# A change to a kernel

A Trainium2 kernel in raw Bass for eight cores. Each change is traced through the code before it is run; then its result is given, and at the end why.

## The inputs

From the reference program:

~~~python
kernel_name = 'mk_seq_postln_d1_jaxref_1024_6555d8'
def setup_inputs(seed: int = 0):
    np.random.seed(seed)
    _w = jnp.asarray
    def _L0_attn_setup():
        import jax, jax.numpy as jnp
        import numpy as np
        B, S, D, H = (2, 2048, 1024, 16)
        HD = D // H
        key = jax.random.key(seed)
        k1, k2, k3 = jax.random.split(key, 3)
        x = jax.random.normal(k1, (B, S, D), dtype=jnp.float32)
        c_attn_kernel = 0.02 * jax.random.normal(k2, (3 * D, D), dtype=jnp.float32)
        c_attn_bias = jnp.zeros((3 * D,), dtype=jnp.float32)
        c_proj_kernel = 0.02 * jax.random.normal(k3, (D, D), dtype=jnp.float32)
        c_proj_bias = jnp.zeros((D,), dtype=jnp.float32)
        return {'hidden_states': x, 'c_attn_kernel': c_attn_kernel, 'c_attn_bias': c_attn_bias, 'c_proj_kernel': c_proj_kernel, 'c_proj_bias': c_proj_bias}
    _L0_attn_in = _L0_attn_setup()
    def _L0_ffn_setup():
        import jax, jax.numpy as jnp
        import numpy as np
        N_EMBD = 1024
        N_STATE = 4096
        key = jax.random.key(seed)
        k_x, k_w1, k_b1, k_w2, k_b2 = jax.random.split(key, 5)
        x = jax.random.normal(k_x, (4, 2048, N_EMBD), dtype=jnp.float32)
        w1 = jax.random.normal(k_w1, (N_EMBD, N_STATE), dtype=jnp.float32) * (1.0 / np.sqrt(N_EMBD))
        b1 = jax.random.normal(k_b1, (N_STATE,), dtype=jnp.float32) * 0.02
        w2 = jax.random.normal(k_w2, (N_STATE, N_EMBD), dtype=jnp.float32) * (1.0 / np.sqrt(N_STATE))
        b2 = jax.random.normal(k_b2, (N_EMBD,), dtype=jnp.float32) * 0.02
        return {'x': x, 'w1': w1, 'b1': b1, 'w2': w2, 'b2': b2}
    _L0_ffn_in = _L0_ffn_setup()
    _d = {
        "L0_attn_hidden_states": _L0_attn_in["hidden_states"],
        "L0_attn_c_attn_kernel": _L0_attn_in["c_attn_kernel"],
        "L0_attn_c_attn_bias": _L0_attn_in["c_attn_bias"],
        "L0_attn_c_proj_kernel": _L0_attn_in["c_proj_kernel"],
        "L0_attn_c_proj_bias": _L0_attn_in["c_proj_bias"],
        "L0_ffn_w1": _L0_ffn_in["w1"],
        "L0_ffn_b1": _L0_ffn_in["b1"],
        "L0_ffn_w2": _L0_ffn_in["w2"],
        "L0_ffn_b2": _L0_ffn_in["b2"],
    }
    _x0 = _d["L0_attn_hidden_states"]
    _d["L0_attn_hidden_states"] = jax.random.normal(jax.random.fold_in(jax.random.key(seed), 1), (8, 4096, 1024), dtype=_x0.dtype)
    del _x0
    return _d
~~~

## The kernel

This version passes the check below. Parts that the changes do not touch are left out, as marked.

~~~python
import numpy as np
import ml_dtypes
from collections import deque
import concourse.bass as bass
import concourse.mybir as mybir
from concourse.bass_utils import run_bass_kernel_spmd
F32 = mybir.dt.float32
BF16 = mybir.dt.bfloat16
AF = mybir.ActivationFunctionType
ALU = mybir.AluOpType
AX = mybir.AxisListType
S = 4096
D = 1024
FF = 4096
NPAIR = 8
NG = 8
QB = 512
NKT = 32
TB = 256
NP = 7
NB = S // TB
EPS = 1e-5
HB = 2 * S + 32 * 260
HALF = 12
REST = 20
HA = 128 * HALF
LATE = 5
# ... lines 28 to 34 left out
UNITS = [(p, g, j) for p, g in BLOCKS for j in range(4 * g + 3)]
NU = len(UNITS)
ROUNDS = 2 * NB
XR = 5
# ... lines 39 to 44 left out
class Plan:
    def __init__(self):
        self.steps = []
        self.count = {}
        self.at = {}
        self.start_of = {}
        self.end_of = {}
        for i, (p, g, j) in enumerate(UNITS):
            if j == 0:
                self.start_of[p, g] = i
            self.end_of[p] = i
        self.late = self.start_of[LATE, 0]
        self.wa_next = 0
# ... lines 58 to 63 stand in the diff
        self.bank_free = [None, None]
        self.bank_next = 0
        self.bank_open = [False, False]
        self.sq_next = 0
# ... lines 68 to 70 left out
        self.wqk_done = {}
        self.wv_done = {}
# ... lines 73 to 84 left out
        self.loaded_at = {}
# ... lines 86 to 89 left out
        self.x2b_free = [None, None]
# ... lines 91 to 95 left out
    def tick(self, sem, *event, by=1):
        self.count[sem] = self.count.get(sem, 0) + by
        self.at[event] = (sem, self.count[sem])
    def step(self, *what):
        self.steps.append(what)
    def load(self, sem, *event):
        self.tick(sem, *event, by=16)
# ... lines 103 to 117 left out
    def bank(self, opens=False):
        i = self.bank_next
        if self.bank_open[i]:
            i = 1 - i
        self.bank_next = 1 - i
        self.bank_open[i] = opens
        return i
# ... lines 125 to 216 left out
    def qk_pairs(self, p, g):
        def part(n):
            def go():
                if n == 0:
                    self.bank_open[0] = self.bank_open[1] = True
                self.step("qkp", p, g, n, tuple(self.bank_free))
                if n == 7:
                    self.tick("bank_full", "qkh", p, g)
                if n == 15:
                    self.tick("bank_full", "qkf", p, g)
                    for qi in range(2):
                        self.tick("bank_out", "qk", p, qi, g)
                        self.bank_free[qi] = ("qk", p, qi, g)
                    for qi in range(2):
                        self.tick("squared", "sq", p, qi, g)
                    self.step("qkp_out", p, g, tuple(self.sq_free))
                    self.wqk_done[p] = ("qkf", p, g)
                    self.bank_open[0] = self.bank_open[1] = False
                    if g == NG - 1 and p + 2 < NPAIR:
                        self.load(f"wqk{p % 2}", "wqk", p + 2)
                        self.step("load_wqk", p + 2)
                    self.ready = self.now + 2
                return n == 7
            return go
        return self.paired(1.0, part)
    def norm_pair(self, p, g):
        def go():
            for qi in range(2):
                self.tick("bank_full", "sum", p, qi, g)
                self.step("sum", p, qi, g, qi, qi, self.bank_free[qi])
                self.sq_free[qi] = ("sum", p, qi, g)
                self.tick("bank_out", "max", p, qi, g)
                self.bank_free[qi] = ("max", p, qi, g)
            self.bound(p, g)
            self.ready = self.now + 2
        self.heads.add(go)
        return [(3.0, go)]
    def v_pairs(self, vp, a):
        def part(n):
            def go():
                if n == 0:
                    self.bank_open[0] = self.bank_open[1] = True
                self.step("vpp", vp, a, n, tuple(self.bank_free))
                if n == 7:
                    self.tick("bank_full", "vh", vp, a)
                if n == 15:
                    self.tick("bank_full", "vf", vp, a)
                    for b in range(2):
                        self.tick("bank_out", "v", vp, a + b)
                        self.bank_free[b] = ("v", vp, a + b)
                    self.wv_done[vp] = ("vf", vp, a)
                    self.bank_open[0] = self.bank_open[1] = False
                    if a == NKT - 2 and vp < 2:
                        self.load(f"wv{vp % 2}", "wv", vp + 2)
                        self.step("load_wv", vp + 2)
                    self.ready = self.now + 1
                return n == 7
            return go
        return self.paired(0.5, part)
    def add(self, steps, need, free):
        self.fill.extend((c, go, need, free) for c, go in steps)
    def defer(self, units, do):
        self.later.append((self.now + units, do))
# ... lines 280 to 283 left out
    def run_fill(self, i, upto=None):
# ... lines 285 to 296 left out
        while self.fill:
            c, go, need, free = self.fill[0]
# ... lines 299 to 333 left out
    def turn(self, k):
# ... lines 335 to 340 left out
        def stored():
            self.load(f"at{k % 4}", "attn", k)
            self.step("store_at", k)
        def there():
            self.turned_g = g
            self.next_at()
# ... lines 347 to 355 stand in the diff
        self.tick("scores", "scores", i)
        self.alternate[1] = True
    def exp(self, i):
# ... lines 359 to 365 left out
    def attention(self):
# ... lines 367 to 373 left out
        self.add(work, start_of[1, 0], 0)
        self.add(tail, start_of[1, 0], 2)
        tail, last_need, free = [], 0, start_of[1, 0]
        for need, (work, nxt) in early:
            if tail:
                self.add(work[:4] + tail, last_need, free)
                self.add(work[4:], need, free)
            else:
                self.add(work, need, free)
# ... lines 383 to 403 stand in the diff
            self.unit_starts(i)
            self.run_halves()
            if i + 1 < NU:
# ... lines 407 to 417 left out
            waiting.append(i)
            hold = 3 if UNITS[waiting[0]][2] == 0 and i + 1 < NU else 2
# ... lines 420 to 438 left out
        while self.turns:
            self.turn(self.turns.popleft()[1])
        self.run_later()
# ... lines 442 to 464 stand in the diff
        after.update({self.end_of[6] + 2 + 9 * c: 6 + c for c in range(3)})
        if i in after:
            self.load_wb(i)
    def load_wa(self, i, gap):
        c = self.wa_next
        if c in (0, 8) or i >= self.wa_at[c - 1] + gap:
            self.wa_next = c + 1
            self.wa_at[c] = i
            self.load(f"wa_{c}", "wa", c)
# ... lines 474 to 479 left out
    def load_x(self, m):
        n, c = divmod(m, 2)
        self.load(f"xr{m % XR}", "xr", n, c)
        self.step("load_x", n, c)
# ... lines 484 to 486 left out
        self.loaded_at[n] = self.now
# ... lines 488 to 493 left out
    def bias(self, n, c):
        self.tick("pooled", "bias", n, c)
        self.step("bias", n, c)
    def norm(self, n, c):
        for what in ("stats", "stats", "mean", "var"):
            self.tick("normed", what, n, c)
        self.tick("pooled", "rstd", n, c)
        self.tick("normed", "shift", n, c)
# ... lines 502 to 518 stand in the diff
        self.step("store", n, c)
        if m + XR < 2 * ROUNDS:
            if self.inside_attention:
                self.defer(5, lambda: self.load_x(m + XR))
            else:
                self.load_x(m + XR)
    def store_x2T(self, n):
        self.load(f"sx{at_place(n)}", "sx", n)
        self.step("store_x2T", n)
    def inside(self):
# ... lines 529 to 543 stand in the diff
        def part(k):
            def go():
                if k == 0:
                    self.bank_open[0] = self.bank_open[1] = True
                self.step("in_proj", n, c, k, tuple(self.bank_free))
                if k == 7:
                    self.tick("bank_full", "projh", n, c)
                if k == 15:
                    self.tick("bank_full", "projf", n, c)
                    for oh in range(2):
                        self.tick("bank_out", "y", n, c, oh)
                        self.bank_free[oh] = ("y", n, c, oh)
                    self.step("in_proj_out", n, c)
                    self.norm1(n, c)
                    self.bank_open[0] = self.bank_open[1] = False
                    self.ready = self.now + 2
                    if c == 1:
                        self.done_at["proj", n] = self.now
                        self.at_free[n] = ("projf", n, 1)
                        self.next_at()
                return k == 7
            return go
        return self.paired(1.0, part)
    def in_turn(self, n):
        out = []
        for c in range(2):
            def go(c=c):
                u = self.bank()
                self.tick("bank_full", "xturned", n, c)
                self.step("xturn", n, c, 4 + u, self.bank_free[u], self.x2t_free.get(n - 1), n - 1)
                self.x2b_free[c] = ("xturned", n, c)
                self.tick("bank_out", "x2T", n, c)
                self.bank_free[u] = ("x2T", n, c)
                if c == 1:
                    self.store_x2T(n)
                self.ready = self.now + 1
            self.heads.add(go)
            out.append((2.0, go))
        return out
    def in_f1(self, n):
        def go():
            for hc in range(HALF):
                self.step("in_f1", n, hc, self.bank_free[hc % 2])
                self.tick("f1_full", "f1", n, hc)
                self.tick("gelu", "gelu", n, hc)
                self.bank_free[hc % 2] = ("gelu", n, hc)
            self.x2t_free[n] = ("f1", n, HALF - 1)
            self.burst = 2
            return True
        self.heads.add(go)
        return [(0.0, go)]
    def in_f2(self, n, c):
        def part(k):
            def go():
                if k == 0:
                    self.bank_open[0] = self.bank_open[1] = True
                self.step("in_f2", n, c, k, tuple(self.bank_free))
                if k == HALF - 1:
                    self.tick("bank_full", "f2h", n, c)
                if k == 2 * HALF - 1:
                    self.tick("bank_full", "f2f", n, c)
                    for oh in range(2):
                        self.tick("bank_out", "acc", n, c, oh)
                        self.bank_free[oh] = ("acc", n, c, oh)
                    self.step("in_f2_out", n, c)
                    self.bank_open[0] = self.bank_open[1] = False
                    self.ready = self.now + 2
                    self.store(n, c)
                    if c == 1:
                        self.bias(n + 2, 0)
                        self.bias(n + 2, 1)
                return k == HALF - 1
            return go
        out = [(1.0, part(k)) for k in range(2 * HALF)]
        self.heads.add(out[0][1])
        return out
# ... lines 620 to 659 left out
        n, hc = BEHIND[ui]
# ... lines 661 to 672 left out
    def finish(self, n):
# ... lines 674 to 682 left out
    def ffn(self):
# ... lines 684 to 690 left out
        for ui, (n, hc) in enumerate(BEHIND):
            last = hidden(n) - 1
# ... lines 693 to 714 left out
            if hc == last:
                steps = self.proj_steps(n + 2) if n + 2 < NB else []
# ... lines 717 to 739 left out
class Queue:
# ... lines 741 to 745 left out
    def wait_ge(self, sem, value):
        if self.passed.get(sem, 0) >= value:
            return
        self.passed[sem] = value
        if not self.on_instruction:
            self.eng.wait_ge(sem, value)
            return
        if self.next and self.next[0] is not sem:
            self.eng.wait_ge(*self.next)
        self.next = (sem, value)
# ... lines 756 to 760 left out
def build_nc():
    nc = bass.Bass("TRN2", target_bir_lowering=False)
    def din(name, shape):
        return nc.dram_tensor(name, shape, F32, kind="ExternalInput").ap()
# ... lines 765 to 768 left out
    wp_d = din("wp", [D, D])
    w1_d = din("w1", [D, FF])
    w2_d = din("w2", [FF, D])
# ... lines 772 to 780 left out
    idb_d = nc.inline_tensor(np.eye(128, dtype=np.float32).astype(ml_dtypes.bfloat16), "idb")
# ... lines 782 to 785 left out
    idb = sb("idb_s", 128, BF16)
# ... lines 787 to 792 left out
    lnst = sb("lnst", 256, F32)
    cexp = sb("cexp", 4, F32)
    rden = sb("rden", 32, F32)
    bvb = sb("bvb", D, F32)
    bigA = sb("xT", 8 * S, BF16)
# ... lines 798 to 800 left out
    bigC = sb("work", 19968, BF16)
# ... lines 802 to 811 left out
    def cut(cols):
        a = bigC[:, c_at[0] : c_at[0] + cols]
# ... lines 814 to 816 left out
    pbuf = [cut(1024) for _ in range(NP)]
    attN = [cut(512) for _ in range(3)]
    attC = [cut(512) for _ in range(4)]
    sq = [cut(512) for _ in range(2)]
    both = c_at[0]
# ... lines 822 to 834 stand in the diff
    w1b += [va[1][:, 2560 * i : 2560 * i + 2560] for i in range(3)]
    w1b += [third[:, 2560 * i : 2560 * i + 2560] for i in range(3)]
    w2b = [bigB[:, 2048 * i : 2048 * i + 2048] for i in range(4)]
# ... lines 838 to 850 stand in the diff
        return PS[:, 512 * i : 512 * i + 512]
    plan = Plan()
    steps = plan.steps
    sems = {name: nc.alloc_semaphore("s_" + name) for name in plan.count}
    def at(*event):
        name, value = plan.at[event]
        return sems[name], value
    t, v, sc, gp, sy = nc.tensor, nc.vector, nc.scalar, nc.gpsimd, nc.sync
    end_values = ("values", NU - 1)
    def rows(n, c):
        return xbuf[(2 * n + c) % XR]
    def tensor_program():
        pe = Queue(t, True)
        def two_tiles(lhs0, rhs0, out0, lhs1, rhs1, out1, start, stop):
            x = t.matmul(out0, lhs0, rhs0, start=start, stop=stop, skip_group_check=True)
            y = t.matmul(out1, lhs1, rhs1, start=start, stop=stop, skip_group_check=True)
            return x, y
# ... lines 868 to 909 left out
        def half(i, swap, first, acc_free):
# ... lines 911 to 920 left out
            for jt, a0, q0 in tiles(g, j):
                for c in range(q0 // 128, 4):
                    for r in range(2):
                        h = r ^ swap
                        o = 130 * NKT * (p % 2) + 130 * jt + 65 * h
                        rows = slice(64 * r, 64 * r + 64)
# ... lines 927 to 933 left out
        for kind, *a in steps:
# ... lines 935 to 960 left out
            elif kind == "v":
                vp, ta, h, u, free = a
                if h == 0:
                    pe.wait_ge(*at(*free))
                    pe.wait_ge(*at("wv", vp))
# ... lines 966 to 971 left out
            elif kind == "qkp":
                p, g, n, free = a
                turned, fc = divmod(n, 8)
# ... lines 975 to 985 left out
                m, last = two_tiles(w[0:64, o0 : o0 + 128], xT[0:64, xs], bank(4 + qi0),
                                    w[64:128, o1 : o1 + 128], xT[64:128, xs], bank(4 + qi1), n == 0, n == 15)
                pe(m)
                if n in (7, 15):
                    last.then_inc(sems["bank_full"], 1)
            elif kind == "vpp":
                vp, ta, n, free = a
                turned, fc = divmod(n, 8)
                if n == 0:
                    pe.wait_ge(*at(*free[0]))
                    pe.wait_ge(*at(*free[1]))
                    pe.wait_ge(*at("wv", vp))
                    pe.wait_ge(*at("x", ta // 4) if ta > 3 else at("x", 0, 6))
                if n == 8:
                    pe.wait_ge(*at("vh", vp, ta))
                u0, u1 = (1, 0) if turned else (0, 1)
# ... lines 1002 to 1004 left out
                m, last = two_tiles(xT[0:64, c0 : c0 + 128], w[0:64, ws], bank(4 + u0)[:, 0:256],
# ... lines 1006 to 1008 left out
                if n in (7, 15):
                    last.then_inc(sems["bank_full"], 1)
            elif kind == "turn":
                k, u, free = a
                pb = bank(4 + u).bitcast(BF16)
                pe.wait_ge(*at("idb"))
# ... lines 1015 to 1019 left out
            elif kind == "between":
                pe.wait_ge(*at(*a[0]))
                pe(t.matmul(bank(4)[:, 0:128], ones, idb, start=True, stop=True))
            elif kind == "in_proj":
                n, c, k, free = a
                turned, f = divmod(k, 8)
                if k == 0:
                    pe.wait_ge(*at("wp"))
                    pe.wait_ge(*at("ar", n))
                    pe.wait_ge(*at(*free[0]))
                    pe.wait_ge(*at(*free[1]))
                if k == 8:
# ... lines 1032 to 1040 stand in the diff
            elif kind == "in_f1":
                n, hc, free = a
                if n == 0 and hc == 0:
                    for f in range(8):
                        pe.wait_ge(*at("wa", f))
                pe.wait_ge(*at("x2T", n, 1))
                pe.wait_ge(*at(*free))
                for f in range(8):
                    m = pe(t.matmul(bank(4 + hc % 2)[:, 0:TB], w1[0][f][:, 128 * hc : 128 * hc + 128], x2T[0][:, f, :],
                                    start=f == 0, stop=f == 7))
                m.then_inc(sems["f1_full"], 1)
# ... lines 1052 to 1059 stand in the diff
                if not turned and c == 0:
                    pe.wait_ge(*at("gelu", n, hc))
                if k == HALF:
# ... lines 1063 to 1069 stand in the diff
                pe(m)
                if k in (HALF - 1, 2 * HALF - 1):
                    last.then_inc(sems["bank_full"], 1)
            elif kind == "proj":
                n, c, oh, k, u, free = a
                if k == 0:
# ... lines 1076 to 1082 stand in the diff
                n, c, u, free, _, _ = a
                pb = bank(u).bitcast(BF16)
                pe.wait_ge(*at(*free))
# ... lines 1086 to 1092 stand in the diff
                n, hc = BEHIND[ui]
                if n == NB and hc == 0:
                    for f in range(8):
                        pe.wait_ge(*at("wb", wb_of[1, f]))
                pe.wait_ge(*at("x2T", n, 1))
                pe.wait_ge(*at(*free))
                for f in range(8):
                    m = pe(t.matmul(bank(4 + ui % 2)[:, 0:TB], w1[n // NB][f][:, 128 * hc : 128 * hc + 128],
                                    x2T[at_place(n)][:, f, :], start=f == 0, stop=f == 7))
                m.then_inc(sems["f1_full"], 1)
            elif kind == "f2":
                ui, = a
                n, hc = BEHIND[ui]
# ... lines 1106 to 1112 stand in the diff
                        pe.wait_ge(*at("exp", NU - 2 + c))
                    elif hc == 0:
                        pe.wait_ge(*at("acc", n - 1, c, oh))
                    m = pe(t.matmul(bank(k), hbuf[ui % 4][:, 128 * c : 128 * c + 128], w[:, 512 * oh : 512 * oh + 512],
                                    start=hc == 0, stop=hc == hidden(n) - 1))
                m.then_inc(sems["f2_done"], 1)
    def scalar_program():
        act = Queue(sc, True)
        for kind, *a in steps:
            if kind == "exp":
# ... lines 1123 to 1129 left out
                act(sc.activation(pb, ps, AF.Exp, bias=cb[:, 8 * p + g : 8 * p + g + 1], scale=0.125)).then_inc(
# ... lines 1131 to 1137 left out
            elif kind == "in_f1":
                n, hc, _ = a
# ... lines 1140 to 1142 left out
                act(sc.activation(h_in[hc], bank(4 + hc % 2)[:, 0:TB], AF.Gelu, bias=b1[:, hc : hc + 1])).then_inc(sems["gelu"], 1)
            elif kind == "f1":
                ui, _ = a
# ... lines 1146 to 1148 left out
                act(sc.activation(hbuf[ui % 4], bank(4 + ui % 2)[:, 0:TB], AF.Gelu, bias=b1[:, row : row + 1])).then_inc(
                    sems["gelu"], 1)
    def vector_program():
        dve = Queue(v, True)
        def set_up():
# ... lines 1154 to 1156 left out
            v.memset(cexp, -0.5).then_inc(sems["set"], 1)
            v.memset(sq[0], 0.0).then_inc(sems["set"], 1)
        def qk_out(p, qi, g, u):
            if g == 0 and p == 0:
                dve.wait_ge(*at("bqk"))
            if p in QK_FROM:
                dve.wait_ge(*at(*plan.q_done[QK_FROM[p]]))
            dve(v.tensor_scalar(qk[qi][p][:, QB * g : QB * g + QB], bank(4 + u),
                                bqk[:, 8 * qi + p : 8 * qi + p + 1], None, ALU.add)).then_inc(sems["bank_out"], 1)
# ... lines 1166 to 1175 left out
        def bound(p, g):
# ... lines 1177 to 1180 left out
            else:
                dve.wait_ge(*at("kmin", p, g - 1))
                dve(v.scalar_tensor_tensor(stat[:, m : m + 1], stat[:, kc : kc + 1], -0.0625, stat[:, m - 1 : m],
                                           ALU.mult, ALU.min)).then_inc(sems["bounds"], 1)
            dve.wait_ge(*at("max", p, 0, g))
            dve.wait_ge(*at("kmin", p, g))
            dve(v.scalar_tensor_tensor(cb[:, 8 * p + g : 8 * p + g + 1], stat[:, qc : qc + 1], -0.0625,
                                       stat[:, m : m + 1], ALU.mult, ALU.add)).then_inc(sems["bounds"], 1)
        def v_out(vp, a, src):
            if vp >= 2:
                dve.wait_ge(*at(*plan.q_done[2 * vp - 3]))
            dve.wait_ge(*at("bv") if vp else at("bv0"))
            dve(v.tensor_tensor(va5[vp % 2][:, a, :, :, 0:64], src.rearrange("p (q h c) -> p q h c", q=2, h=2),
                                bvb[:, 256 * vp : 256 * vp + 256].rearrange("p (q h c) -> p q h c", q=2, h=2),
                                ALU.add)).then_inc(sems["bank_out"], 1)
        def divide(k, i):
# ... lines 1197 to 1202 left out
            if k >= 3:
                dve.wait_ge(*at("turned", k - 3))
            dve.wait_ge(*at("recip", k))
            dve(v.tensor_tensor(attN[n].rearrange("p (q h e) -> p h q e", q=4, h=2), acc[:, :, :, 0:64],
                                r.broadcast_to([128, 2, 4, 64]), ALU.mult)).then_inc(sems["bank_out"], 1)
        def stats(n, c):
            o = 64 * (n // NB) + 32 * c
            y = rows(n, c)
            for h in range(2):
                dve.wait_ge(*at("acc" if n >= NB else "y", n, c, h))
                dve(v.bn_stats(lnst[:, o + 6 * h : o + 6 * h + 6], y[:, 512 * h : 512 * h + 512])).then_inc(
                    sems["normed"], 1)
            dve.wait_ge(*at("stats", n, c))
            dve(v.bn_aggr(lnst[:, o + 12 : o + 14], lnst[:, o : o + 12])).then_inc(sems["normed"], 1)
            dve.wait_ge(*at("mean", n, c))
            dve(v.tensor_scalar_add(lnst[:, o + 14 : o + 15], lnst[:, o + 13 : o + 14], EPS)).then_inc(
                sems["normed"], 1)
        def shift(n, c):
            o = 64 * (n // NB) + 32 * c
            dve.wait_ge(*at("rstd", n, c))
            dve(v.scalar_tensor_tensor(lnst[:, o + 17 : o + 18], lnst[:, o + 12 : o + 13], -1.0,
                                       lnst[:, o + 16 : o + 17], ALU.mult, ALU.mult)).then_inc(sems["normed"], 1)
            dve.wait_ge(*at("shift", n, c))
            return rows(n, c), lnst[:, o + 16 : o + 17], lnst[:, o + 17 : o + 18]
        def proj_out(n, c, oh, u):
            y = rows(n, c)[:, 512 * oh : 512 * oh + 512]
            dve.wait_ge(*at("bias", n, c))
            dve(v.tensor_tensor(y, bank(u), y, ALU.add)).then_inc(sems["bank_out"], 1)
        set_up()
        for kind, *a in steps:
# ... lines 1233 to 1247 left out
            elif kind == "qk" and a[3] == 7:
                p, qi, g, _, u, _ = a
                dve.wait_ge(*at("qkf", p, qi, g))
# ... lines 1251 to 1253 left out
            elif kind == "sum":
                p, qi, g, _, u, _ = a
                norm_max(p, qi, g, 4 + u)
            elif kind == "v" and a[2] == 3:
                vp, ta, _, u, _ = a
                dve.wait_ge(*at("vf", vp, ta))
                v_out(vp, ta, bank(4 + u)[:, 0:256])
            elif kind == "qkp_out":
                p, g, free = a
                dve.wait_ge(*at("qkf", p, g))
# ... lines 1264 to 1267 left out
            elif kind == "vpp" and a[2] == 15:
                vp, ta, _, _ = a
                dve.wait_ge(*at("vf", vp, ta))
# ... lines 1271 to 1285 left out
            elif kind == "turn":
                k, u, _ = a
                if k >= 4:
                    dve.wait_ge(*at("attn", k - 4))
                dve.wait_ge(*at("turned", k))
                dve(v.tensor_copy(attC[k % 4], bank(4 + u).bitcast(BF16)[:, 0:512])).then_inc(sems["bank_out"], 1)
            elif kind == "proj" and a[3] == 7:
                n, c, oh, _, u, _ = a
                dve.wait_ge(*at("projf", n, c, oh))
                proj_out(n, c, oh, u)
            elif kind == "in_proj_out":
                n, c = a
                dve.wait_ge(*at("projf", n, c))
                for oh in range(2):
                    proj_out(n, c, oh, 4 + oh)
            elif kind == "in_f2_out":
                n, c = a
                dve.wait_ge(*at("aff", n, c))
                dve.wait_ge(*at("f2f", n, c))
                for oh in range(2):
# ... lines 1306 to 1321 stand in the diff
                    dve.wait_ge(*at(*x2t_free))
                    dve.wait_ge(*at("sx", n0))
                dve.wait_ge(*at("xturned", n, c))
                dve(v.tensor_copy(x2T[at_place(n)][:, :, 128 * c : 128 * c + 128],
                                  bank(u).bitcast(BF16).rearrange("p (f c) -> p f c", f=8))).then_inc(
                    sems["bank_out"], 1)
            elif kind == "empty":
                n, = a
                dve.wait_ge(*at("f2", n, hidden(n) - 1))
                for c in range(2):
                    dve.wait_ge(*at("aff", n, c) if n < NB else at("b2", n, c))
                    for oh in range(2):
                        y = rows(n, c)[:, 512 * oh : 512 * oh + 512]
                        dve(v.tensor_tensor(y, bank(2 * c + oh), y, ALU.add)).then_inc(sems["f2_out"], 1)
            elif kind == "finish":
                n, = a
                for c in range(2):
                    stats(n, c)
                    y, scale, offset = shift(n, c)
                    dve(v.tensor_scalar(y, y, scale, offset, ALU.mult, ALU.add)).then_inc(sems["normed"], 1)
    def gpsimd_program():
        pool = Queue(gp, False)
        turns = [0]
        def in_turn(instruction):
            turns[0] += 1
            instruction.then_inc(sems["pooled"], 1)
# ... lines 1348 to 1353 stand in the diff
            if f % 4 == 0:
                gp.dma_start(out=wqk0[:, :, 128 * f : 128 * f + 512],
                             in_=wqk0_d[:, :, 128 * f : 128 * f + 512]).then_inc(sems[f"wqk0_{f}"], 16)
            gp.dma_start(out=xTv[:, f : f + 2, 0, :],
                         in_=xb_d[0][:, QB * f : QB * f + 2 * QB].rearrange("p (f c) -> p f c", f=2)).then_inc(
                sems[f"x0_{f}"], 16)
            if f % 4 == 0:
                gp.dma_start(out=wv[0][:, 256 * f : 256 * f + 1024],
                             in_=wv_d[0][:, 256 * f : 256 * f + 1024]).then_inc(sems[f"wv0_{f}"], 16)
        gp.dma_start(out=wqk[1], in_=wqk_d[1]).then_inc(sems["wqk1"], 16)
        for g in range(1, NG):
            gp.dma_start(out=xTv[:, :, g, :], in_=xb_d[g].rearrange("p (f c) -> p f c", f=8)).then_inc(
                sems[f"x{g}"], 16)
        gp.dma_start(out=wv[1], in_=wv_d[1]).then_inc(sems["wv1"], 16)
        for kind, *a in steps:
            if kind == "load_wqk":
                p, = a
                pool.wait_ge(*at(*plan.wqk_done[p - 2]))
                gp.dma_start(out=wqk[p % 2], in_=wqk_d[p]).then_inc(sems[f"wqk{p % 2}"], 16)
            elif kind == "load_wv":
                vp, = a
# ... lines 1375 to 1400 stand in the diff
                    pool.wait_ge(*at(*plan.q_done[5]))
                if c == 6:
                    pool.wait_ge(*at(*plan.q_done[6]))
                if c == 9:
                    pool.wait_ge(*at(*end_values))
                if c == 17:
                    pool.wait_ge(*at("turned", len(BLOCKS) - 1))
                if when[0] is None:
# ... lines 1409 to 1412 left out
                if which == 1:
                    gp.dma_start(out=w1b[k], in_=w1_d[128 * k : 128 * k + 128, HA:FF]).then_inc(sems[f"wb_{c}"], 16)
                else:
                    r = HA + 256 * k
                    gp.dma_start(out=w2b[k].rearrange("p (k c) -> p k c", k=2),
                                 in_=w2_d[r : r + 256, :].rearrange("(k p) c -> p k c", p=128)).then_inc(
                        sems[f"wb_{c}"], 16)
            elif kind == "bias" or kind == "add_b2":
                n = a[0]
                for c in (range(2) if kind == "add_b2" else (a[1],)):
                    pool.wait_ge(*at("xr", n, c))
# ... lines 1424 to 1437 stand in the diff
            r = TB * (n % NB) + 128 * c
            return dram[r : r + 128, :]
        def load_x(n, c):
            m = 2 * n + c
            if m >= XR:
                sp.wait_ge(*at("st", *divmod(m - XR, 2)))
            elif m == 0:
                sp.wait_ge(*at(*plan.q_done[LATE - 1]))
            if n >= NB:
                sp.wait_ge(*at("st", n - NB, c))
            sy.dma_start(out=xbuf[m % XR], in_=half(x_d if n < NB else y_d, n, c)).then_inc(sems[f"xr{m % XR}"], 16)
        def load_at(n, free):
            if n == INSIDE + 1:
                sp.wait_ge(*at(*end_values))
            if n == 0:
                sp.wait_ge(*at(*plan.wqk_done[NPAIR - 1]))
                sp.wait_ge(*at(*plan.wv_done[3]))
# ... lines 1455 to 1459 left out
            sy.dma_start(out=atb[at_place(n)], in_=attn_d[:, :, TB * n : TB * n + TB]).then_inc(
                sems[f"ar{at_place(n)}"], 16)
        def store(n, c):
            for oh in range(2):
                sp.wait_ge(*at("acc", n, c, oh))
            m = 2 * n + c
            sy.dma_start(out=half(y_d, n, c), in_=xbuf[m % XR]).then_inc(sems[f"st{m % XR}"], 16)
        def finish(n):
            for c in range(2):
                m = 2 * n + c
                sp.wait_ge(*at("out", n, c))
                sy.dma_start(out=half(out_d, n, c), in_=xbuf[m % XR]).then_inc(sems[f"st{m % XR}"], 16)
# ... lines 1472 to 1476 left out
        sy.dma_start(out=idb, in_=idb_d.ap()).then_inc(sems["idb"], 16)
# ... lines 1478 to 1480 left out
        for kind, *a in steps:
# ... lines 1482 to 1489 left out
            elif kind == "load_b2":
                sp.wait_ge(*at("bias", NB - 1, 1))
# ... lines 1492 to 1496 left out
            elif kind == "load_x2T":
# ... lines 1498 to 1501 left out
                sp.wait_ge(*at("sx", n - NB))
                sy.dma_start(out=x2T[at_place(n)], in_=x2t_d[n - NB].rearrange("p (f c) -> p f c", f=8)).then_inc(
# ... lines 1504 to 1506 left out
            elif kind == "store_x2T":
                n, = a
                for c in range(2):
                    sp.wait_ge(*at("x2T", n, c))
                sy.dma_start(out=x2t_d[n].rearrange("p (f c) -> p f c", f=8), in_=x2T[at_place(n)]).then_inc(
# ... lines 1512 to 1514 left out
        for m in range(XR):
            sp.wait_ge(sems[f"st{m}"], plan.count[f"st{m}"])
    with nc.Block() as blk:
        @blk.tensor
        def _(eng):
            tensor_program()
        @blk.scalar
        def _(eng):
            scalar_program()
        @blk.vector
        def _(eng):
            vector_program()
        @blk.gpsimd
        def _(eng):
            gpsimd_program()
        @blk.sync
        def _(eng):
# ... lines 1532 to 1553 left out
        maps.append(dict(shared, x=c(x[i]), xb=xb))
# ... lines 1555 to 1561 left out
~~~

## The check

Each version is built for the chip and then run in the instruction-level simulator with its race detector on. The run must end, and the outputs must be finite and agree with the reference within bounds. A version can fail by a data race, a semaphore race, a deadlock, NaN or inf, wrong values, a read of memory that it has not written, or a refusal by the build. The simulator fills memory that was never written with NaN and refuses most reads of bytes that still belong to an earlier tile.

## Change 1, to the kernel above

~~~diff
--- before.py
+++ after.py
@@ -58,6 +58,7 @@
         self.wa_at = {}
         self.wb_next = 0
         self.through = False
+        self.at_wp = []
         self.later = []
         self.inside_attention = True
         self.begun = None
@@ -347,9 +348,9 @@
         if p < LATE:
             stored()
         else:
-            self.defer(2, stored)
+            self.defer(5, stored)
         if p == NPAIR - 1:
-            self.defer(5, there)
+            self.defer(8, there)
     def scores(self, i):
         assert i < NP or ("values", i - NP) in self.at
         self.step("scores", i, self.slot_free.get(i))
@@ -383,21 +384,32 @@
             tail, last_need = nxt, need
         self.add(tail, last_need, 0)
         later = []
+        def need_of(p, g):
+            if p < LATE - 1:
+                return start_of[p, g]
+            if p == LATE - 1:
+                return start_of[p, 0] - 12 + 2 * g
+            return min(start_of[p, g], self.late - (110, 60, 6)[p - LATE] + 5 * g)
         for p, g in BLOCKS:
             if p > 1 or g > 3:
-                need = start_of[p, g]
-                if p == LATE - 1:
-                    need = start_of[p, 0] - 12 + 2 * g
-                elif p >= LATE:
-                    need = min(need, self.late - (110, 60, 6)[p - LATE] + 5 * g)
-                later.append((need, self.qk_pairs(p, g) + self.norm_pair(p, g),
+                later.append((need_of(p, g), 0, self.qk_pairs(p, g), self.norm_pair(p, g),
                               self.end_of[QK_FROM[p]] + 4 if p in QK_FROM else 0))
-                if p % 2 == 0:
-                    vs = [x for a in range(4 * g, 4 * g + 4, 2) for x in self.v_pairs(p // 2, a)]
-                    need = need + 4 * g if p < LATE else min(need, self.late - 7 + 5 * g)
-                    later.append((need, vs, self.end_of[p - 3] + 4 if p > 3 else 0))
-        for need, steps, free in sorted(later, key=lambda x: x[0]):
+        for vp in range(4):
+            for m in range(0 if vp else 8, 16):
+                g = m // 2
+                need = {0: start_of[0, g], 1: start_of[2, g],
+                        2: need_of(3 + m // 8, m % 8), 3: need_of(6 + m // 8, m % 8)}[vp]
+                later.append((need, 1 + m, self.v_pairs(vp, 2 * m), [], self.end_of[2 * vp - 3] + 4 if vp > 1 else 0))
+        norm = []
+        for need, _, steps, after, free in sorted(later, key=lambda x: x[:2]):
+            if after:
+                self.add(norm, need, 0)
+                norm = []
             self.add(steps, need, free)
+            if norm:
+                self.add(norm, need, 0)
+            norm = after
+        self.add(norm, start_of[NPAIR - 1, NG - 1], 0)
         waiting = deque()
         for i, (p, g, j) in enumerate(UNITS):
             self.run_later(i)
@@ -442,23 +454,26 @@
         self.inside_attention = False
     def unit_starts(self, i):
         qkf, vf = ("qkf", NPAIR - 1, NG - 1), ("vf", 3, NKT - 2)
-        if self.wa_next < 8 and ("qkf", NPAIR - 1, 2) in self.at and ("vf", 3, 10) in self.at:
+        if "wp" not in self.at_wp and ("qkf", NPAIR - 1, 1) in self.at and ("vf", 3, 6) in self.at:
+            self.at_wp.append("wp")
+            self.load("wp", "wp")
+            self.step("load_wp")
+        if self.wa_next < 8 and ("qkf", NPAIR - 1, 4) in self.at and ("vf", 3, 18) in self.at:
             self.load_wa(i, 3)
-        if not self.through and qkf in self.at and vf in self.at and self.wa_next >= 8:
+        if not self.through and qkf in self.at and vf in self.at:
             self.through = True
-            self.load("wp", "wp")
-            self.step("load_wp", i)
             self.load("bp", "bp")
             self.step("load_bp")
+        if i == self.late + 2:
+            for m in range(XR):
+                self.load_x(m)
         if self.through and self.begun is None and i >= self.late + 2:
             self.begun = i
-            for m in range(XR):
-                self.load_x(m)
             self.inside()
             self.next_at()
-        if self.through and 8 <= self.wa_next < 8 + HALF // 2 and self.begun is not None:
+        if self.through and 8 <= self.wa_next < 16 and self.begun is not None:
             self.load_wa(i, 4)
-        if self.begun is not None and i == self.begun + 8:
+        if self.begun is not None and i == self.begun + 5:
             for m in range(4):
                 self.bias(*divmod(m, 2))
         after = {self.end_of[5] + 2 + 5 * c: c for c in range(6)}
@@ -502,17 +517,9 @@
     def norm1(self, n, c):
         for what in ("stats", "stats", "mean", "var"):
             self.tick("normed", what, n, c)
-        self.tick("pooled", "rstd", n, c)
-        self.step("norm1", n, c)
-        def apply():
-            self.tick("normed", "shift", n, c)
-            self.tick("normed", "x2b", n, c)
-            self.tick("normed", "aff", n, c)
-            self.step("norm1_apply", n, c, self.x2b_free[c])
-        if self.inside_attention:
-            self.defer(2, apply)
-        else:
-            apply()
+        for what in ("rstd", "shift", "x2b", "aff"):
+            self.tick("pooled", what, n, c)
+        self.step("norm1", n, c, self.x2b_free[c])
     def store(self, n, c):
         m = 2 * n + c
         self.load(f"st{m % XR}", "st", n, c)
@@ -529,15 +536,15 @@
         need = NU + 2
         def proj(n):
             for c in range(2):
-                self.add(self.in_proj(n, c), need, lambda i: max(self.loaded_at.get(n, NU) + 8, self.begun + 10))
+                self.add(self.in_proj(n, c), need, lambda i: max(self.loaded_at.get(n, NU) + 8, self.begun + 8))
         def turn(n):
             self.add(self.in_turn(n), need, lambda i: self.done_at["proj", n] + 6)
         proj(0)
         turn(0)
         for n in range(INSIDE):
-            self.add(self.in_f1(n), need, lambda i: self.wa_at.get(7, NU) + 8)
+            self.add(self.in_f1(n), need, lambda i: self.wa_at.get(7, NU) + 5)
             proj(n + 1)
-            self.add(self.in_f2(n, 0), need, lambda i: self.wa_at.get(7 + HALF // 2, NU) + 8)
+            self.add(self.in_f2(n, 0), need, lambda i: self.wa_at.get(15, NU) + 4)
             turn(n + 1)
             self.add(self.in_f2(n, 1), need, 0)
     def in_proj(self, n, c):
@@ -822,13 +829,14 @@
     wqk = [cut(2048) for _ in range(2)]
     wv = [cut(2048) for _ in range(2)]
     xTf = bigA.rearrange("p (f c) -> p f c", f=8)
-    w1a = [bigA[:, S * f : S * f + HA] for f in range(8)]
-    w2a = [bigA[:, S * c + HA : S * c + HA + 2048] for c in range(HALF // 2)]
-    x2b = bigA[:, S * 6 + HA : S * 6 + HA + 2048]
-    h_in = [bigA[:, S * 7 + HA + TB * i : S * 7 + HA + TB * i + TB] for i in range(8)]
+    wpT = xTf[:, :, 0:1024]
+    w1a = [xTf[:, f, 1024 : 1024 + HA] for f in range(8)]
+    w2a = [bigC[:, both + 1024 * k : both + 1024 * k + 1024] for k in range(8)]
+    w2a += [xTf[:, k, 3072:4096] for k in range(HALF - 8)]
+    x2b = [xTf[:, 4 + c, 3072:4096] for c in range(2)]
+    h_in = [xTf[:, 6 + i // 4, 3072 + TB * (i % 4) : 3072 + TB * (i % 4) + TB] for i in range(8)]
     hbuf = [sq[i // 2][:, TB * (i % 2) : TB * (i % 2) + TB] for i in range(4)]
     h_in += hbuf
-    wpT = bigC[:, both : both + 8192]
     xbuf = [bigB[:, HB + 2048 * i : HB + 2048 * i + 2048].bitcast(F32) for i in range(4)]
     xbuf.append(va[0][:, 0:2048].bitcast(F32))
     w1b = [va[0][:, 2048 + 2560 * i : 4608 + 2560 * i] for i in range(2)]
@@ -838,13 +846,13 @@
     w2b += [fourth[:, 2048 * i : 2048 * i + 2048] for i in range(4)]
     w2b += [bigC[:, 0:2048], bigC[:, 6144:8192]]
     w1 = [w1a, w1b]
-    w2 = [w2a, w2b]
+    w2 = [w2a, [w2b[k // 2][:, 1024 * (k % 2) : 1024 * (k % 2) + 1024] for k in range(REST)]]
     wb_order = [(2, c) for c in range(4)] + [(1, f) for f in (0, 1, 5, 6, 7)]
     wb_order += [(1, f) for f in (2, 3, 4)] + [(2, c) for c in range(4, 10)]
     wb_of = {x: i for i, x in enumerate(wb_order)}
-    x2T = [xTf[:, :, HA + 2048 : HA + 2048 + TB],
+    x2T = [xTf[:, :, 1024 + HA : 1024 + HA + TB],
            bigC[:, 2048:4096].rearrange("p (f c) -> p f c", f=8)]
-    atb = [xTf[:, :, HA + 2048 + TB : HA + 2048 + 2 * TB],
+    atb = [xTf[:, :, 1024 + HA + TB : 1024 + HA + 2 * TB],
            bigC[:, 4096:6144].rearrange("p (f c) -> p f c", f=8)]
     PS = nc.alloc_psum_tensor("ps", [128, 4096], F32).ap()
     def bank(i):
@@ -1032,9 +1040,9 @@
                     pe.wait_ge(*at("projh", n, c))
                 u0, u1 = (1, 0) if turned else (0, 1)
                 ts = slice(128 * c, 128 * c + 128)
-                w0, w1_ = 1024 * f + 512 * u0, 1024 * f + 512 * u1
-                m, last = two_tiles(atb[0][0:64, f, ts], wpT[0:64, w0 : w0 + 512], bank(4 + u0),
-                                    atb[0][64:128, f, ts], wpT[64:128, w1_ : w1_ + 512], bank(4 + u1), k == 0, k == 15)
+                w0, w1_ = 512 * u0, 512 * u1
+                m, last = two_tiles(atb[0][0:64, f, ts], wpT[0:64, f, w0 : w0 + 512], bank(4 + u0),
+                                    atb[0][64:128, f, ts], wpT[64:128, f, w1_ : w1_ + 512], bank(4 + u1), k == 0, k == 15)
                 pe(m)
                 if k in (7, 15):
                     last.then_inc(sems["bank_full"], 1)
@@ -1052,8 +1060,8 @@
             elif kind == "in_f2":
                 n, c, k, free = a
                 turned, hc = divmod(k, HALF)
-                if n == 0 and c == 0 and not turned and hc % 2 == 0:
-                    pe.wait_ge(*at("wa", 8 + hc // 2))
+                if n == 0 and c == 0 and not turned:
+                    pe.wait_ge(*at("wa", 8 + (hc // 2 if hc < 8 else hc - 4)))
                 if k == 0:
                     pe.wait_ge(*at(*free[0]))
                     pe.wait_ge(*at(*free[1]))
@@ -1063,7 +1071,7 @@
                     pe.wait_ge(*at("f2h", n, c))
                 u0, u1 = (1, 0) if turned else (0, 1)
                 hs = slice(128 * c, 128 * c + 128)
-                w = w2[0][hc // 2][:, 1024 * (hc % 2) : 1024 * (hc % 2) + 1024]
+                w = w2[0][hc]
                 m, last = two_tiles(h_in[hc][0:64, hs], w[0:64, 512 * u0 : 512 * u0 + 512], bank(4 + u0),
                                     h_in[hc][64:128, hs], w[64:128, 512 * u1 : 512 * u1 + 512], bank(4 + u1),
                                     k == 0, k == 2 * HALF - 1)
@@ -1076,7 +1084,7 @@
                     pe.wait_ge(*at(*free))
                     pe.wait_ge(*at("ar", n))
                 m = pe(t.matmul(bank(u), atb[at_place(n)][:, k, 128 * c : 128 * c + 128],
-                                wpT[:, 1024 * k + 512 * oh : 1024 * k + 512 * oh + 512], start=k == 0, stop=k == 7))
+                                wpT[:, k, 512 * oh : 512 * oh + 512], start=k == 0, stop=k == 7))
                 if k == 7:
                     m.then_inc(sems["bank_full"], 1)
             elif kind == "xturn":
@@ -1086,7 +1094,7 @@
                 pe.wait_ge(*at("x2b", n, c))
                 for f in range(8):
                     m = pe(t.transpose(pb[:, 128 * f : 128 * f + 128],
-                                       x2b[:, 1024 * c + 128 * f : 1024 * c + 128 * f + 128], idb))
+                                       x2b[c][:, 128 * f : 128 * f + 128], idb))
                 m.then_inc(sems["bank_full"], 1)
             elif kind == "f1":
                 ui, free = a
@@ -1106,7 +1114,7 @@
                 if n == NB and hc % 2 == 0:
                     pe.wait_ge(*at("wb", wb_of[2, hc // 2]))
                 pe.wait_ge(*at("gelu", n, hc))
-                w = w2[n // NB][hc // 2][:, 1024 * (hc % 2) : 1024 * (hc % 2) + 1024]
+                w = w2[n // NB][hc]
                 for k in range(4):
                     c, oh = divmod(k, 2)
                     if ui == 0:
@@ -1306,16 +1314,7 @@
                     y = rows(n, c)[:, 512 * oh : 512 * oh + 512]
                     dve(v.tensor_tensor(y, bank(4 + oh), y, ALU.add)).then_inc(sems["bank_out"], 1)
             elif kind == "norm1":
-                stats(*a)
-            elif kind == "norm1_apply":
-                n, c, x2b_free = a
-                y, scale, offset = shift(n, c)
-                if x2b_free:
-                    dve.wait_ge(*at(*x2b_free))
-                dve(v.tensor_scalar(x2b[:, 1024 * c : 1024 * c + 1024], y, scale, offset, ALU.mult, ALU.add)).then_inc(
-                    sems["normed"], 1)
-                dve.wait_ge(*at("x2b", n, c))
-                dve(v.tensor_scalar(y, y, scale, offset, ALU.mult, ALU.add)).then_inc(sems["normed"], 1)
+                stats(*a[:2])
             elif kind == "xturn":
                 n, c, u, _, x2t_free, n0 = a
                 if x2t_free:
@@ -1348,6 +1347,12 @@
         def last_done():
             if turns[0]:
                 pool.wait_ge(sems["pooled"], turns[0])
+        def rstd(n, c):
+            o = 64 * (n // NB) + 32 * c
+            pool.wait_ge(*at("cexp"))
+            pool.wait_ge(*at("var", n, c))
+            last_done()
+            in_turn(gp.tensor_tensor(lnst[:, o + 16 : o + 17], lnst[:, o + 14 : o + 15], cexp[:, 0:1], ALU.pow))
         wqk0 = wqk[0].rearrange("p (i c) -> p i c", i=2)
         wqk0_d = wqk_d[0].rearrange("p (i c) -> p i c", i=2)
         for f in range(0, 8, 2):
@@ -1375,26 +1380,28 @@
                 pool.wait_ge(*at(*plan.wv_done[vp - 2]))
                 gp.dma_start(out=wv[vp % 2], in_=wv_d[vp]).then_inc(sems[f"wv{vp % 2}"], 16)
             elif kind == "load_wp":
-                pool.wait_ge(*at(*plan.wqk_done[NPAIR - 1]))
-                pool.wait_ge(*at(*plan.wv_done[3]))
-                gp.dma_start(out=wpT.rearrange("p (k c) -> p k c", k=8),
-                             in_=wp_d.rearrange("(k p) c -> p k c", p=128)).then_inc(sems["wp"], 16)
+                pool.wait_ge(*at("qkf", NPAIR - 1, 1))
+                pool.wait_ge(*at("vf", 3, 6))
+                gp.dma_start(out=wpT, in_=wp_d.rearrange("(k p) c -> p k c", p=128)).then_inc(sems["wp"], 16)
             elif kind == "load_wa":
                 c, i = a
                 if c == 0:
-                    pool.wait_ge(*at("qkf", NPAIR - 1, 2))
-                    pool.wait_ge(*at("vf", 3, 10))
+                    pool.wait_ge(*at("qkf", NPAIR - 1, 4))
+                    pool.wait_ge(*at("vf", 3, 18))
                 if c == 8:
                     pool.wait_ge(*at(*plan.wqk_done[NPAIR - 1]))
                     pool.wait_ge(*at(*plan.wv_done[3]))
                 pool.wait_ge(*at("scores", i))
                 if c < 8:
                     gp.dma_start(out=w1a[c], in_=w1_d[128 * c : 128 * c + 128, 0:HA]).then_inc(sems[f"wa_{c}"], 16)
-                else:
-                    r = 256 * (c - 8)
-                    gp.dma_start(out=w2a[c - 8].rearrange("p (k c) -> p k c", k=2),
+                elif c < 12:
+                    r, o = 256 * (c - 8), both + 2048 * (c - 8)
+                    gp.dma_start(out=bigC[:, o : o + 2048].rearrange("p (k c) -> p k c", k=2),
                                  in_=w2_d[r : r + 256, :].rearrange("(k p) c -> p k c", p=128)).then_inc(
                         sems[f"wa_{c}"], 16)
+                else:
+                    r = 128 * (c - 4)
+                    gp.dma_start(out=w2a[c - 4], in_=w2_d[r : r + 128, :]).then_inc(sems[f"wa_{c}"], 16)
             elif kind == "load_wb":
                 c, *when = a
                 if c == 0:
@@ -1424,14 +1431,24 @@
                     pool.wait_ge(*at("bp" if kind == "bias" else "b2"))
                     last_done()
                     in_turn(gp.tensor_tensor(rows(n, c), rows(n, c), bvb, ALU.add))
-            elif kind == "norm1" or kind == "finish":
-                n = a[0]
-                for c in (range(2) if kind == "finish" else (a[1],)):
-                    o = 64 * (n // NB) + 32 * c
-                    pool.wait_ge(*at("cexp"))
-                    pool.wait_ge(*at("var", n, c))
-                    last_done()
-                    in_turn(gp.tensor_tensor(lnst[:, o + 16 : o + 17], lnst[:, o + 14 : o + 15], cexp[:, 0:1], ALU.pow))
+            elif kind == "norm1":
+                n, c, x2b_free = a
+                rstd(n, c)
+                o, y = 32 * c, rows(n, c)
+                last_done()
+                in_turn(gp.scalar_tensor_tensor(lnst[:, o + 17 : o + 18], lnst[:, o + 12 : o + 13], -1.0,
+                                                lnst[:, o + 16 : o + 17], ALU.mult, ALU.mult))
+                if x2b_free:
+                    pool.wait_ge(*at(*x2b_free))
+                last_done()
+                in_turn(gp.tensor_scalar(x2b[c], y, lnst[:, o + 16 : o + 17], lnst[:, o + 17 : o + 18],
+                                         ALU.mult, ALU.add))
+                last_done()
+                in_turn(gp.tensor_scalar(y, y, lnst[:, o + 16 : o + 17], lnst[:, o + 17 : o + 18],
+                                         ALU.mult, ALU.add))
+            elif kind == "finish":
+                for c in range(2):
+                    rstd(a[0], c)
     def sync_program():
         sp = Queue(sy, False)
         def half(dram, n, c):
~~~

### Trace

1. Hunks in order.
   - `Plan.__init__` gains `at_wp`. `turn` defers `stored` 5 and `there` 8 units.
   - `attention` re-sorts fill work: V pairs are queued singly, and each `norm_pair` goes after the next item's start.
   - `unit_starts` moves the `wp` load earlier, extends the second group of `wa` loads to 8–15, and puts `load_x` at `late + 2`.
   - `norm1` moves shift, x2b and aff ticks from `normed` to `pooled`. `inside` changes free times.
   - bigA/bigC are relaid: `wpT`, `w1a`, `w2a`, `x2b`, `h_in`, `x2T[0]`, `atb[0]`.
   - PE index changes follow in in_proj, in_f2, proj, xturn and f2. DVE loses norm1_apply. Pool gains a helper `rstd`, new loads and three norm1 operations.

2. bigA layout, per f of 4096 columns: `wpT` 0–1024, `w1a` 1024–2560 (HA = 1536), `x2T[0]` 2560–2816, `atb[0]` 2816–3072. The last 1024 hold `w2a[8..11]` for f 0–3, `x2b[0..1]` for f 4–5, and eight 256-column `h_in` for f 6–7. Nothing overlaps. bigC: 7·1024 + 3·512 + 4·512 + 2·512 = 11776 = `both`; adding 8·1024 gives 19968, exactly its width. The printed late uses (`x2T[1]`, `atb[1]`, `w2b`) end at 8192. No new space is taken.

3. Does `wp` overwrite x columns still being projected? It waits for `("qkf", 7, 1)` and `("vf", 3, 6)`. Group 1 ends at token 1024; V tiles 6 and 7 end at 1024. Sort keys: qk(6,1) late−55, v(3, m=3) late−45, qk(7,1) late−1. Earlier readers of those columns therefore precede the awaited matmuls on PE, and the Trainium skill's TensorE page says matmuls complete in program order. Closed.

4. `wa` 0 waits for `("qkf", 7, 4)` (tokens to 2560) and `("vf", 3, 18)` (tiles 18, 19, also 2560), exactly the end of `w1a`. Later `wa` loads follow on the same queue. `wa` 8 waits for `wqk_done[7]` and `wv_done[3]`, which guard both bigC 11776–19968 and the xT tails. Pair 6's last read (late−25) precedes pair 7's (late+29). Closed.

5. w2 indexing. c = 8 loads rows 0–255 into columns `both`..`both+2048`, which are `w2a[0]` and `w2a[1]`; c = 11 gives 6 and 7; c = 12 loads row 1024 into `w2a[8]`; c = 15 loads row 1408 into `w2a[11]`. PE waits: hc 0 → 8, hc 7 → 11, hc 8 → 12, hc 11 → 15. The list has 12 entries for HALF = 12, and the second list 20 for REST = 20. All match.

6. Semaphores for norm1. The plan ticks `normed` for stats, stats, mean, var; DVE's `stats` issues exactly four. It ticks `pooled` for rstd, shift, x2b, aff; Pool issues four `in_turn` operations in that order, each behind `last_done()`. Bias operations increment the same semaphore in the same step order. Each count has one incrementing engine. Consistent.

7. Removing DVE's shift drops its wait on `rstd`. Can `stats(1, c)` overwrite `lnst` while Pool still reads for n = 0? Stats write o..o+14; Pool's rstd reads o+14, and shift reads o+12. The queue is turn(0), f1(0), proj(1). DVE's x2T copy waits `xturned(0, c)`; PE's transpose waits `x2b(0, c)`, which follows rstd and shift on Pool with completed waits. So those reads are done. Pool's aff may still run, but reads only o+16 and o+17, which stats never write. The same holds for inside n = 1, since turn(n+1) precedes proj(n+2). The order after attention sits in left-out lines of `ffn`; f1 needs the transposed tile before later projections there too.

8. x2b and y. Pool writes `x2b[c]` after `xturned` of the previous n, and its first write follows var → projf → `ar` 0, which is behind all xT projections. Pool's y read follows `var`, after both bn_stats. Consumers `in_f2_out` and `empty` wait on `aff`; `store` waits on `acc`. Operands are SBUF only, so GpSimd's PSUM ban is not met. The Trainium skill does not list `scalar_tensor_tensor` for GpSimd, but describes two-input Pool elementwise work.

9. Early `load_x`. Step m = 0 waits `q_done[4]`. `xbuf[4]` is `va[0]` 0–2048, inside the even-pair half (130·32 = 4160), last used by pair 4. The other four are not to be rewritten by live pairs, whose data would otherwise clash with x already loaded during pairs 5–7. SP stalls until pair 4's values, which need only earlier stores. No cycle.

10. Does the delayed norm miss its use? `sum` must precede the exps of (p, g). Norm always lands before the next qk pair, so `sq` is not overwritten. For pairs 2, 3, 4 and 7 a V item with the same need usually follows; pairs 5 and 6 run far ahead. For pair 1, g > 3, the next item may have a need after `start_of[1, g]`. If fill ran only at its deadline, exp would wait for a `sum` queued behind values, a cycle. `run_fill` also spends per-unit cost `c`, but its lines are left out, so this stays a possibility, not a finding.

11. V order by need: vp 1 m → start_of[2, m//2]; vp 2 m = 15 → start_of[4,0]+2; vp 3 m = 15 → late+29. All precede first use in their pairs, and the free bounds `end_of[2·vp−3]+4` match the old ones. `stored` at 5 and `there` at 8 keep their order; attC reuse waits on `attn`.

12. Forecast: every printed layout, count and wait agrees. The riskiest new access is Pool's norm over `lnst` and x2b, closed by `pe.wait_ge(*at("x2b", n, c))` and the DVE copy's wait on `xturned`. The remaining doubt is the late need of pair 1's norm, which would show as a deadlock. A pass is likelier.

Verdict before the run: it passes the check (chance of passing: 70 in 100).

### Result

The version was refused by the build.

~~~text
ValueError: I-35398: Engine Pool is invalid for TensorScalarPtr instruction. Must be DVE. A scalar_tensor_tensor runs only on the Vector engine (DVE), and the compiler refuses the program. Use nc.vector.scalar_tensor_tensor
  line 1575, in kernel: nc = build_nc()
  line 1544, in build_nc: @blk.gpsimd
  line 1546, in _: gpsimd_program()
  line 1439, in gpsimd_program: in_turn(gp.scalar_tensor_tensor(lnst[:, o + 17 : o + 18], lnst[:, o + 12 : o + 13], -1.0,
~~~

## Trying a fix

The build refuses the instruction at line 1439 because `scalar_tensor_tensor` is accepted on the Vector engine only; lines 1575, 1544 and 1546 are just the call path. Change 1 moved the whole of norm1 to Pool and carried over this DVE form. It computes one column, mean times -1.0 times the reciprocal deviation, from `lnst` columns o+12 and o+16 into o+17. Both factors besides the mean are scalars: one per partition, one constant. A repair that stays on Pool can supply that product in a form Pool accepts, here as one instruction that keeps the second of the four `pooled` roles in order: rstd, shift, x2b, aff. A `tensor_scalar` does so, like the two beneath it. Moving shift back to DVE would restore part of the handover that the change removed. The other printed `scalar_tensor_tensor` calls are all on `v`.

~~~diff
--- before.py
+++ after.py
@@ -1437,6 +1437,6 @@
                 o, y = 32 * c, rows(n, c)
                 last_done()
-                in_turn(gp.scalar_tensor_tensor(lnst[:, o + 17 : o + 18], lnst[:, o + 12 : o + 13], -1.0,
-                                                lnst[:, o + 16 : o + 17], ALU.mult, ALU.mult))
+                in_turn(gp.tensor_scalar(lnst[:, o + 17 : o + 18], lnst[:, o + 12 : o + 13],
+                                         lnst[:, o + 16 : o + 17], -1.0, ALU.mult, ALU.mult))
                 if x2b_free:
                     pool.wait_ge(*at(*x2b_free))
~~~

The new line gives the same product, with the same reads, write and single `pooled` increment, so no count or space moves. Its risk is the form: Pool must take a `tensor_scalar` with a per-partition scalar, which the next two instructions of norm1 need as well, and the message names a pointer-scalar instruction. Behind the refusal, the delayed norm of pair 1 and the early loads have never been run. A pass is somewhat likelier than not. Chance of passing: 66 in 100.

The patched version passed the check.

The run confirms that Pool accepts `tensor_scalar` with a per-partition scalar and the constant -1.0, and the two calls after it; the patched version was not run on a chip. The patch cures the fault. One sentence of the try is too wide: change 1 did not move the whole of norm1 to Pool. The statistics stay on `v` and `rstd` was on Pool before; only shift, x2b and aff moved. The patch gives up nothing of the change: the product stays on Pool, with one `pooled` increment. Issuing it on `v` would be legal too, at the price of two waits: the Vector engine's on `rstd`, and Pool's on the product.

## Why change 1 failed

The rule is the message's: `scalar_tensor_tensor` belongs to the Vector engine alone, whatever memory its operands lie in. Before the change `norm1_apply` formed this column through `shift`, on `v`, which kept it legal; Pool's printed compute was `gp.tensor_tensor` only. The steps are expanded before any engine's program is emitted, so the refusal does not depend on the data.

On a chip. The build refuses this version, so no program exists and nothing reaches a chip.

The trace in hindsight. Step 8 went wrong. On the legality of the new Pool operations it asked only whether Pool touched PSUM, then leaned on "two-input Pool elementwise work", which is a different instruction, `tensor_tensor`. Every printed `scalar_tensor_tensor` of the kernel before the change (in `bound` and `shift`) is on `v`. The moved call was therefore an untested pairing of instruction and engine, as were the two new `gp.tensor_scalar` calls, and it should have stayed open.

Step 10 left a possible deadlock over the delayed norm. The patched version keeps that order and passes, so no deadlock occurred there. Step 1 was loose on the same code: a pending `norm_pair` is queued before the next item when that item is a qk pair, and after it only when it is a V pair.

Step 7's finding on `lnst` holds, and the patched version reads and writes the same columns. Step 12 ranked the Pool norm as riskiest, but for its ordering rather than for the instruction's engine, and its forecast of a pass was wrong.

To carry over. When a change moves an instruction from the Vector engine to Pool, check that exact instruction's legality on Pool; `scalar_tensor_tensor` is refused there, though this kernel's `tensor_tensor` and `tensor_scalar` calls are accepted.
